# A change to a kernel

A Trainium2 kernel in raw Bass. Each change is traced through the code before it is run; then its result is given, and at the end why.

## The inputs

From the reference program:

~~~python
kernel_name = 'mk_macaron_d1_jaxref_r4_9d2037'
~~~

The reference program's inputs, by name, type and shape:

~~~text
L0_attn_resid: float32 [4, 1024, 256]
L0_attn_norm_w: float32 [256]
L0_attn_skip_w: float32 [512, 256]
L0_attn_in_w: float32 [512, 256]
L0_attn_conv_w: float32 [512, 4]
L0_attn_conv_b: float32 [512]
L0_attn_wd1: float32 [64, 512]
L0_attn_wd2: float32 [512, 64]
L0_attn_wd2_b: float32 [512]
L0_attn_wB: float32 [16, 512]
L0_attn_wC: float32 [16, 512]
L0_attn_A_log: float32 [512, 16]
L0_attn_W_D: float32 [512]
L0_attn_out_w: float32 [256, 512]
L0_ffn_cn_w1: float32 [256, 256]
L0_ffn_cn_b1: float32 [256]
L0_ffn_cn_w2: float32 [256, 128]
L0_ffn_cn_b2: float32 [128]
L0_ffn_cn_w3: float32 [128, 64]
L0_ffn_cn_b3: float32 [64]
L0_ffn_cn_w4: float32 [64, 1]
L0_ffn_cn_b4: float32 [1]
L0_ffn_gc_w1: float32 [256, 128]
L0_ffn_gc_b1: float32 [128]
L0_ffn_gc_w2: float32 [128, 64]
L0_ffn_gc_b2: float32 [64]
L0_ffn_gc_w3: float32 [64, 1]
L0_ffn_gc_b3: float32 [1]
L0_ffn_adaptive_range: float32 [1]
~~~

## The kernel

This version passes the check below. Parts that the changes do not touch are left out, as marked.

~~~python
from contextlib import ExitStack
import concourse.bass as bass
from concourse import mybir
F32 = mybir.dt.float32
BF16 = mybir.dt.bfloat16
F32R = mybir.dt.float32r
ALU = mybir.AluOpType
ACT = mybir.ActivationFunctionType
AX = mybir.AxisListType
P = 128
BATCH, SEQ, DIM = 4, 1024, 256
INNER, STATE, RANK, TAPS = 512, 16, 64, 4
EPS = 1e-5
KD = DIM // P
KE = INNER // P
TILES = BATCH * SEQ // P
BT = SEQ // P
BANK = 512
HALVES = SEQ // BANK
XROWS = RANK + 2 * STATE
H3 = 64
CYCLES = 3
# ... lines 23 to 38 left out
    def __init__(self, engine, sem):
        self.engine, self.sem, self.count = engine, sem, 0
    def __call__(self, instruction):
        self.count += 1
        instruction.then_inc(self.sem, 1)
        self.engine.wait_ge(self.sem, self.count)
def ffn(nc, mem, name, load_sem, store, measured, measure_next):
    STEPS = CYCLES * BATCH
    HEAD, TAIL = -1, STEPS
    x_tok, w256, w128, w64 = mem["x_tok"], mem["w256"], mem["w128"], mem["w64"]
    ident = mem["ident"]
    HB = BT // HALVES
    STACK = 34
    AB_RING = 3
    def batch(s):
        return s // (2 * CYCLES) * 2 + s % 2
    def cycle(s):
        return s % (2 * CYCLES) // 2
    def step(b, c):
        return b // 2 * 2 * CYCLES + 2 * c + b % 2
    BESIDE = [
        (HEAD, 0, "T", 0, 0, HEAD, 0), (HEAD, 0, "T", 0, 1, HEAD, 0),
        (HEAD, 0, "A", 0, 0, HEAD, 0), (HEAD, 0, "A", 0, 1, 0, 1),
        (0, 0, "B", 0, 0, 0, 2), (0, 1, "B", 0, 1, 0, 2), (0, 2, "g", 0, 0, 0, 3),
        (0, 3, "T", 1, 0, 0, 4), (0, 3, "g", 0, 1, 0, 4), (0, 3, "T", 1, 1, 0, 4),
        (1, 0, "A", 1, 0, 1, 0), (1, 0, "g", 0, 2, 1, 0), (1, 1, "A", 1, 1, 1, 1),
        (1, 2, "B", 1, 0, 1, 3), (1, 2, "g", 1, 0, 1, 3), (1, 3, "B", 1, 1, 1, 4), (1, 3, "g", 1, 1, 1, 4),
        (2, 0, "g", 1, 2, 2, 1), (2, 0, "T", 2, 0, 2, 1), (2, 1, "T", 2, 1, 2, 2), (2, 2, "A", 2, 0, 2, 3),
        (2, 3, "A", 2, 1, 3, 1),
        (3, 0, "B", 2, 0, 3, 1), (3, 1, "B", 2, 1, 3, 2), (3, 2, "T", 3, 0, 3, 3), (3, 3, "T", 3, 1, 4, 1),
        (4, 0, "A", 3, 0, 4, 1), (4, 0, "g", 2, 0, 4, 1), (4, 1, "A", 3, 1, 4, 2), (4, 1, "g", 2, 1, 4, 2),
        (4, 2, "g", 2, 2, 4, 3),
        (5, 0, "g", 3, 0, 5, 1), (5, 1, "g", 3, 1, 5, 2), (5, 1, "B", 3, 0, 5, 2), (5, 2, "g", 3, 2, 5, 3),
        (6, 0, "C", 0, 0, None, None), (6, 1, "B", 3, 1, 6, 2), (7, 0, "C", 1, 0, None, None),
        (11, 3, "C", 2, 0, None, None), (TAIL, 1, "C", 3, 0, None, None),
    ]
    USES = [w[2:5] for w in BESIDE]
    PAIR_OF = {use: 2 + n if n < 2 else n % 2 for n, use in enumerate(USES)}
    def coupled(s, h):
        return (batch(s) // 2 * 2 * (CYCLES - 1) + cycle(s) * 2 + s % 2) * HALVES + h + 1
    def turned(s, h):
        return (batch(s) * HALVES) + h + 1 if cycle(s) == 0 else None
    with ExitStack() as ctx:
        sb = lambda n, s, d=F32: ctx.enter_context(nc.sbuf_tensor(f"{name}_{n}", s, d))
        sem = lambda n: ctx.enter_context(nc.semaphore(f"{name}_{n}"))
        pair = [ctx.enter_context(nc.psum_tensor(f"{name}_pair{i}", [P, 2, BANK], F32)) for i in range(4)]
        stats = sb("stats", [P, TILES, 6])
        moments = mem["moments"]
        std = sb("std", [P, TILES])
        rstd = sb("rstd", [P, TILES])
        z_tok = sb("z_tok", [P, TILES, DIM])
# ... lines 90 to 99 left out
        g2 = sb("g2", [H3, BATCH])
        gt = sb("gt", [P, BATCH])
        constant = sb("constant", [P, BATCH])
        base = sb("base", [P, BATCH])
        slope = sb("slope", [P, 1])
        half_b4 = sb("half_b4", [P, 2])
        h1 = sb("h1", [P, KD, SEQ])
        h2 = sb("h2", [P, SEQ])
        h3 = sb("h3", [P, BANK])
        coef = sb("coef", [P, 12, BT])
        stats_ready, moments_ready, std_ready, rstd_ready = sem("stats"), sem("moments"), sem("std"), sem("rstd")
        z_ready, total_ready, base_ready, constants = sem("zr"), sem("totalr"), sem("baser"), sem("constants")
        beside_done, beside_read = sem("beside"), sem("besider")
        l2_done, l3_done, l4_done = sem("l2"), sem("l3"), sem("l4")
        h1_ready, h2_ready, h3_ready, th_ready = sem("h1r"), sem("h2r"), sem("h3r"), sem("thr")
        coupling, scaled, a_ready = sem("coupling"), sem("scaled"), sem("ar")
        part_ready, b_ready = sem("partr"), sem("br")
        kept = [[sem(f"kept{i}{h}") for h in range(HALVES)] for i in range(2)]
        coef_read, coef_part, coef_ready = sem("coefread"), sem("coefpart"), sem("coefr")
        first_added, first_act, added, stored = sem("first"), sem("firsta"), sem("added"), sem("stored")
        block = ctx.enter_context(nc.Block())
        ALONE = 2
        def w(t, table, key, k=None):
            o, n = table[key]
            return t[:, k, o:o + n] if k is not None else t[:, o:o + n]
        def done_count(use):
            return USES.index(use) + 1
        def wait_read(engine, use):
            before = USES[:USES.index(use) + 1]
            of_c = sum(u[0] == "C" for u in before)
            if use[0] == "C":
                engine.wait_ge(coef_read, of_c)
            else:
                engine.wait_ge(beside_read, len(before) - of_c)
        def wait_kept(engine, s, h):
            engine.wait_ge(kept[batch(s) % 2][h], 16 * (batch(s) // 2 * (CYCLES - 1) + cycle(s) + 1))
        def half(h):
            return slice(h * BANK, (h + 1) * BANK)
        def over_m(t):
            return t.unsqueeze(1).to_broadcast([P, KD, BANK])
        def wait_added(engine, b):
            engine.wait_ge(added, (b + 1) * BT * 2)
        @block.vector
        def _(dve):
            chain = Chain(dve, base_ready)
            def moments_of(batches):
                if batches[0] in measured:
                    return
                for b in batches:
                    if load_sem is not None:
                        dve.wait_ge(load_sem["x"], b + 1)
                    for t in range(b * BT, (b + 1) * BT):
                        last = nc.vector.bn_stats(stats[:, t, :], x_tok[:, t, :])
                last.then_inc(stats_ready, 1)
                dve.wait_ge(stats_ready, stats_count[batches] - len(measured))
                for b in batches:
                    for t in range(b * BT, (b + 1) * BT):
                        last = nc.vector.bn_aggr(moments[:, t, :], stats[:, t, :])
                last.then_inc(moments_ready, 1)
            stats_count = {(0,): 1, (1,): 2, (2, 3): 3}
            def invert(batches):
                ts = slice(batches[0] * BT, (batches[-1] + 1) * BT)
                dve.wait_ge(std_ready, stats_count[batches])
                nc.vector.reciprocal(rstd[:, ts], std[:, ts]).then_inc(rstd_ready, 1)
                dve.wait_ge(rstd_ready, stats_count[batches])
            def normalise(b):
                for t in range(BT):
                    o = b * BT + t
                    nc.vector.tensor_scalar(z_tok[:, o, :], x_tok[:, o, :], moments[:, o, 0:1], rstd[:, o:o + 1],
                                            ALU.subtract, ALU.mult).then_inc(z_ready, 1)
            def sum_up(b):
                wait_read(dve, ("T", b, 1))
                nc.vector.tensor_reduce(total[:, :, b:b + 1], z[:, b % 2].unsqueeze(2), AX.X, ALU.add)\
                    .then_inc(total_ready, 1)
            def coupling_base(b):
                wait_read(dve, ("g", b, 2))
                one = slice(b, b + 1)
                chain(nc.vector.tensor_scalar(constant[:, one], gt[:, one], w(w128, W128, "ar"), 0.7,
                                              ALU.mult, ALU.mult))
                chain(nc.vector.tensor_scalar(base[:, one], constant[:, one], 0.1, None, ALU.add))
            def update(s, h):
                b, n = batch(s), coupled(s, h)
                c = cpl[:, b % 2, half(h)]
                dve.wait_ge(th_ready, s * HALVES + h + 1)
                nc.vector.tensor_scalar(c, c, slope[:, 0:1], base[:, b:b + 1], ALU.mult, ALU.add).then_inc(coupling, 1)
                dve.wait_ge(coupling, n)
                if cycle(s) == 0:
                    wait_read(dve, ("B", b, h))
                    if b >= 2:
                        dve.wait_ge(h1_ready, (step(b - 2, 1) + 1) * 4)
                        dve.wait_ge(a_ready, coupled(step(b - 2, 1), h))
                    to, other = a1[:, b % 2, :, half(h)], a[:, b % AB_RING, :, half(h)]
                else:
                    dve.wait_ge(b_ready, turned(step(b, 0), h))
                    dve.wait_ge(a_ready, coupled(step(b, 0), h))
                    dve.wait_ge(h1_ready, (step(b, 0) + 1) * 4)
                    to, other = a[:, b % AB_RING, :, half(h)], a1[:, b % 2, :, half(h)]
                nc.vector.tensor_tensor(to, b_[:, b % AB_RING, :, half(h)], over_m(c), ALU.mult).then_inc(scaled, 1)
                dve.wait_ge(scaled, n)
                nc.vector.tensor_tensor(to, to, other, ALU.add).then_inc(a_ready, 1)
            def turn(s):
                b = batch(s)
                if b > 0:
                    dve.wait_ge(b_ready, turned(s, 0) - 1)
                for h in range(HALVES):
                    nc.vector.tensor_tensor(part[:, h], a[:, b % AB_RING, :, half(h)],
                                            over_m(cpl[:, b % 2, half(h)]), ALU.mult).then_inc(part_ready, 1)
                for h in range(HALVES):
                    from_b = b_[:, b % AB_RING, :, half(h)]
                    dve.wait_ge(part_ready, turned(s, h))
                    nc.vector.tensor_tensor(from_b, from_b, part[:, h], ALU.subtract).then_inc(b_ready, 1)
            def coefficients(b):
                ts = slice(b * BT, (b + 1) * BT)
                src = pair[PAIR_OF["C", b, 0]][:, 0, 0:BT * STACK].rearrange("p (t q) -> p t q", q=STACK)
                at = lambda j: coef[:, j, :]
                dve.wait_ge(beside_done, done_count(("C", b, 0)))
                if b > 0:
                    wait_added(dve, b - 1)
                part_base = 4 * b
                for j in range(2):
                    nc.vector.tensor_copy(at(j), src[:, :, 32 + j])
                nc.vector.tensor_scalar(at(2), src[:, :, 0], slope[:, 0:1], base[:, b:b + 1],
                                        ALU.mult, ALU.add).then_inc(coef_read, 1)
                dve.wait_ge(coef_read, b + 1)
                nc.vector.tensor_tensor(at(3), at(0), at(1), ALU.mult)
                nc.vector.tensor_tensor(at(4), at(0), at(1), ALU.add).then_inc(coef_part, 1)
                dve.wait_ge(coef_part, part_base + 1)
                nc.vector.tensor_tensor(at(5), at(2), at(3), ALU.mult)
                nc.vector.tensor_tensor(at(6), at(2), at(4), ALU.mult)
                nc.vector.tensor_tensor(at(0), at(2), at(4), ALU.add).then_inc(coef_part, 1)
                dve.wait_ge(coef_part, part_base + 2)
                nc.vector.tensor_tensor(at(6), at(3), at(6), ALU.add)
                nc.vector.tensor_tensor(at(5), at(0), at(5), ALU.subtract).then_inc(coef_part, 1)
                dve.wait_ge(coef_part, part_base + 3)
                nc.vector.tensor_scalar(at(7), at(6), -0.5, 0.5, ALU.mult, ALU.add).then_inc(coef_part, 1)
                nc.vector.tensor_scalar(at(8), at(5), 0.5, None, ALU.mult)
                nc.vector.tensor_scalar(at(9), at(5), -0.5, None, ALU.mult)
                dve.wait_ge(coef_part, part_base + 4)
                nc.vector.tensor_tensor(at(3), at(7), rstd[:, ts], ALU.mult).then_inc(coef_ready, 1)
                dve.wait_ge(coef_ready, 2 * b + 1)
                nc.vector.tensor_scalar(at(10), at(3), 1.0, None, ALU.add)
                nc.vector.scalar_tensor_tensor(at(11), at(3), -1.0, moments[:, ts, 0], ALU.mult, ALU.mult)\
                    .then_inc(coef_ready, 1)
                dve.wait_ge(coef_ready, 2 * b + 2)
            def finish(b):
                coefficients(b)
                if b == ALONE:
                    for t in range(BT):
                        at = b * BT + t
                        op = nc.vector.scalar_tensor_tensor(x_tok[:, at, :], z_tok[:, at, :], coef[:, 7, t:t + 1],
                                                            x_tok[:, at, :], ALU.mult, ALU.add)
                    op.then_inc(first_added, 1)
                    dve.wait_ge(first_added, 1)
                for t in range(BT):
                    at, c = b * BT + t, slice(t, t + 1)
                    if b != ALONE:
                        dve.wait_ge(first_act, (b - (b > ALONE)) * BT + t + 1)
                    nc.vector.scalar_tensor_tensor(x_tok[:, at, :P], z_tok[:, at, P:], coef[:, 8, c], x_tok[:, at, :P],
                                                   ALU.mult, ALU.add).then_inc(added, 1)
                    nc.vector.scalar_tensor_tensor(x_tok[:, at, P:], z_tok[:, at, :P], coef[:, 9, c], x_tok[:, at, P:],
                                                   ALU.mult, ALU.add).then_inc(added, 1)
            def measure(b):
                wait_added(dve, b)
                for t in range(b * BT, (b + 1) * BT):
                    last = nc.vector.bn_stats(stats[:, t, :], x_tok[:, t, :])
                last.then_inc(stats_ready, 1)
                dve.wait_ge(stats_ready, 4 + b)
                for t in range(b * BT, (b + 1) * BT):
                    nc.vector.bn_aggr(moments[:, t, :], stats[:, t, :])
            moments_of((0,))
# ... lines 270 to 275 left out
            nc.vector.tensor_scalar(half_b4[:, 1:2], w(w128, W128, "gb3"), 0.5, None, ALU.mult)
            nc.vector.tensor_scalar(slope[:, :], w(w128, W128, "ar"), 0.3, None, ALU.mult).then_inc(constants, 1)
            dve.wait_ge(constants, 1)
            moments_of((1,))
            invert((1,))
            normalise(1)
            sum_up(0)
            moments_of((2, 3))
            invert((2, 3))
            normalise(2)
            sum_up(1)
            coupling_base(0)
            for s in range(1, STEPS + 1):
                if cycle(s - 1) < CYCLES - 1:
                    for h in range(HALVES):
                        update(s - 1, h)
                if s == 1:
                    coupling_base(1)
                if cycle(s - 1) == 0:
                    turn(s - 1)
                if s == 1:
                    normalise(3)
                if s in (3, 4):
                    sum_up(s - 1)
                if s in (5, 6):
                    coupling_base(s - 3)
                if s in (6, 7):
                    finish(s - 6)
                if s in (9, 10) and measure_next:
                    measure(s - 9)
            finish(2)
            if measure_next:
                measure(2)
            finish(3)
            if measure_next:
                measure(3)
        @block.tensor
        def _(pe):
            def layer2(s, h):
                pe.wait_ge(h1_ready, s * 4 + h * 2 + 2)
                if s == 0:
                    wait_read(pe, ("T", 0, 0))
                else:
                    pe.wait_ge(h2_ready, (s - 1) * HALVES + h + 1)
                for k in range(KD):
                    last = nc.tensor.matmul(pair[2][:, h, :], w(w256, W256, "w2", k), h1[:, k, half(h)],
                                            start=k == 0, stop=k == KD - 1)
                last.then_inc(l2_done, 1)
            def layer3(s):
                pe.wait_ge(h2_ready, s * HALVES + 2)
                if s == 0:
                    wait_read(pe, ("T", 0, 1))
                else:
                    pe.wait_ge(th_ready, s * HALVES - 1)
                for h in range(HALVES):
                    last = nc.tensor.matmul(pair[3][h * H3:(h + 1) * H3, 0, :], w(w128, W128, "w3"),
                                            h2[:, half(h)], start=True, stop=True)
                last.then_inc(l3_done, 1)
            def layer4(s):
                pe.wait_ge(h3_ready, s + 1)
                if s > 0:
                    pe.wait_ge(th_ready, s * HALVES)
                o = W128["w4"][0]
                for h in range(HALVES):
                    nc.tensor.matmul(pair[3][:, h, :], w128[h * H3:(h + 1) * H3, o:o + P],
                                     h3[h * H3:(h + 1) * H3, :], start=True, stop=True).then_inc(l4_done, 1)
            def work(use):
# ... lines 343 to 347 left out
                if kind == "T":
                    pe.wait_ge(z_ready, b * BT + (n + 1) * HB)
                    for k in range(KD):
                        for i in range(HB):
# ... lines 352 to 365 left out
                elif kind == "C":
                    s = step(b, CYCLES - 1)
                    pe.wait_ge(th_ready, (s + 1) * HALVES)
                    for h in range(HALVES):
                        wait_kept(pe, step(b, CYCLES - 2), h)
                    for t in range(BT):
                        last = nc.tensor.transpose(out[:, 0, t * STACK:(t + 1) * STACK],
# ... lines 373 to 386 left out
                last.then_inc(beside_done, 1)
            def beside(s, place):
                for at in BESIDE:
                    if at[:2] == (s, place):
                        work(at[2:5])
            if load_sem is not None:
                pe.wait_ge(load_sem["ident"], 2)
                pe.wait_ge(load_sem["weights"], 48)
            beside(HEAD, 0)
            for s in range(STEPS):
                beside(s, 0)
                if s > 0:
                    layer3(s - 1)
                beside(s, 1)
                layer2(s, 0)
                if s > 0:
                    layer4(s - 1)
                beside(s, 2)
                layer2(s, 1)
                beside(s, 3)
            layer3(STEPS - 1)
            layer4(STEPS - 1)
            beside(TAIL, 1)
        @block.scalar
        def _(act):
            def deviation(batches, count):
                ts = slice(batches[0] * BT, (batches[-1] + 1) * BT)
                if batches[0] not in measured:
                    act.wait_ge(moments_ready, count - len(measured))
                nc.scalar.activation(std[:, ts], moments[:, ts, 1], ACT.Sqrt, bias=mem["eps"][:, 0:1])\
                    .then_inc(std_ready, 1)
            def gelu1(s, h, m):
                b, o = batch(s), W128["b1"][0] + m
                if cycle(s) == 0:
                    wait_read(act, ("A", b, h))
                    source = a[:, b % AB_RING, m, half(h)]
                else:
                    act.wait_ge(a_ready, coupled(step(b, cycle(s) - 1), h))
                    source = (a1[:, b % 2] if cycle(s) == 1 else a[:, b % AB_RING])[:, m, half(h)]
                if s > 0:
                    act.wait_ge(l2_done, (s - 1) * HALVES + h + 1)
                nc.scalar.activation(h1[:, m, half(h)], source, ACT.Gelu, bias=w128[:, o:o + 1]).then_inc(h1_ready, 1)
            def gelu2(s, h):
                act.wait_ge(l2_done, s * HALVES + h + 1)
                if s > 0:
                    act.wait_ge(l3_done, s)
                nc.scalar.activation(h2[:, half(h)], pair[2][:, h, :], ACT.Gelu, bias=w(w128, W128, "b2"))\
                    .then_inc(h2_ready, 1)
            def gelu3(s):
                act.wait_ge(l3_done, s + 1)
                if s > 0:
                    act.wait_ge(l4_done, s * HALVES)
                nc.scalar.activation(h3[:, :], pair[3][:, 0, :], ACT.Gelu, bias=w(w128, W128, "b3"))\
                    .then_inc(h3_ready, 1)
            def tanh4(s, h):
                b = batch(s)
                act.wait_ge(l4_done, s * HALVES + h + 1)
                ps = slice(0, P)
                to = cpl
                if cycle(s) == CYCLES - 1:
                    ps = slice(0, 32)
                    to = stack
                    if b >= 2:
                        act.wait_ge(beside_done, done_count(("C", b - 2, 0)))
                elif cycle(s) > 0 or b >= 2:
                    before = step(b, 0) if cycle(s) > 0 else step(b - 2, CYCLES - 2)
                    act.wait_ge(a_ready, coupled(before, h))
                    wait_kept(act, before, h)
                    if cycle(s) > 0:
                        act.wait_ge(b_ready, turned(before, h))
                nc.scalar.activation(to[ps, b % 2, half(h)], pair[3][ps, h, :], ACT.Tanh, bias=half_b4[ps, 0:1],
                                     scale=0.5).then_inc(th_ready, 1)
            def finish(b):
                act.wait_ge(coef_ready, 2 * b + 2)
                for t in range(BT):
                    at = b * BT + t
                    nc.scalar.activation(x_tok[:, at, :], x_tok[:, at, :], ACT.Identity, scale=coef[:, 10, t:t + 1],
                                         bias=coef[:, 11, t:t + 1]).then_inc(first_act, 1)
            def read(s, place):
                for at in BESIDE:
                    if at[5:] != (s, place):
                        continue
                    kind, b, n = at[2:5]
                    act.wait_ge(beside_done, done_count(at[2:5]))
                    source, one = pair[PAIR_OF[at[2:5]]], slice(b, b + 1)
                    if kind == "T":
                        if b >= 2:
                            act.wait_ge(beside_done, done_count(("B", b - 2, n)))
                            act.wait_ge(total_ready, b - 1)
                        op = nc.scalar.activation(z[:, b % 2, :, half(n)], source[:, :, :], ACT.Copy)
                    elif kind in ("A", "B"):
                        to = a if kind == "A" else b_
                        if b >= AB_RING and kind == "A":
                            act.wait_ge(h1_ready, step(b - AB_RING, CYCLES - 1) * 4 + 2 * n + 2)
                        elif b >= AB_RING:
                            act.wait_ge(a_ready, coupled(step(b - AB_RING, CYCLES - 2), n))
                        op = nc.scalar.activation(to[:, b % AB_RING, :, half(n)], source[:, :, :], ACT.Copy)
                    elif n == 0:
                        op = nc.scalar.activation(g1[:, one], source[:, 0, 0:1], ACT.Gelu, bias=w(w128, W128, "gb1"),
                                                  scale=1.0 / SEQ)
                    elif n == 1:
                        op = nc.scalar.activation(g2[:, one], source[0:H3, 0, 0:1], ACT.Gelu,
                                                  bias=w64[:, W64["gb2"][0]:][:, 0:1])
                    else:
                        act.wait_ge(constants, 1)
                        op = nc.scalar.activation(gt[:, one], source[:, 0, 0:1], ACT.Tanh, bias=half_b4[:, 1:2],
                                                  scale=0.5)
                    op.then_inc(beside_read, 1)
            deviation((0,), 1)
            read(HEAD, 0)
            deviation((1,), 2)
            if load_sem is not None:
                act.wait_ge(load_sem["weights"], 48)
            for s in range(STEPS):
                read(s, 0)
                gelu1(s, 0, 0)
                gelu1(s, 0, 1)
                read(s, 1)
                if s > 0:
                    gelu3(s - 1)
                gelu1(s, 1, 0)
                gelu1(s, 1, 1)
                read(s, 2)
                if s == 0:
                    deviation((2, 3), 3)
                gelu2(s, 0)
                if s > 0:
                    tanh4(s - 1, 0)
                    tanh4(s - 1, 1)
                read(s, 3)
                gelu2(s, 1)
                read(s, 4)
                if s in (6, 7):
                    finish(s - 6)
            gelu3(STEPS - 1)
            tanh4(STEPS - 1, 0)
            tanh4(STEPS - 1, 1)
            finish(3)
        @block.sync
        def _(sp):
            if load_sem is not None:
                for b in range(BATCH):
                    sp.wait_ge(load_sem[f"x{b}"], 16)
                    sp.sem_inc(load_sem["x"], 1)
            for s in range(STEPS):
                if cycle(s) < CYCLES - 1:
                    for h in range(HALVES):
                        b, row = batch(s), 32 + cycle(s)
                        sp.wait_ge(coupling, coupled(s, h))
                        if b >= 2:
                            sp.wait_ge(beside_done, done_count(("C", b - 2, 0)))
                        sp.dma_start(stack[row:row + 1, b % 2, half(h)], cpl[0:1, b % 2, half(h)])\
                            .then_inc(kept[b % 2][h], 16)
            if store is not None:
                for b in range(BATCH):
                    wait_added(sp, b)
                    ts = slice(b * BT, (b + 1) * BT)
                    sp.dma_start(store[:, ts, :], x_tok[:, ts, :]).then_inc(stored, 16)
                sp.wait_ge(stored, BATCH * 16)
            if load_sem is not None:
                sp.wait_ge(load_sem["late_weights"], 32)
def setup(nc, mem, load_sem, ins):
    x_tok = mem["x_tok"]
# ... lines 550 to 552 left out
        def _(sp):
            for b in range(BATCH):
                if b == 1:
                    sp.wait_ge(load_sem["weights"], 48)
                sp.dma_start(x_tok[:, b * BT:(b + 1) * BT, :], ins["x"][:, b * BT:(b + 1) * BT, :])\
                    .then_inc(load_sem[f"x{b}"], 16)
            sp.dma_start(mem["w256"][:, :, :first], ins["w256"][:, :, :first]).then_inc(load_sem["late_weights"], 16)
            sp.dma_start(mem["w512"][...], ins["w512"]).then_inc(load_sem["late_weights"], 16)
        @block.scalar
        def _(act):
            act.dma_start(mem["w256"][:, :, first:], ins["w256"][:, :, first:]).then_inc(load_sem["weights"], 16)
            for n in ("w128", "w64"):
                act.dma_start(mem[n][...], ins[n]).then_inc(load_sem["weights"], 16)
        @block.vector
        def _(dve):
            nc.vector.memset(mem["eps"][:, :], EPS)
        @block.gpsimd
        def _(pool):
            nc.gpsimd.memset(mem["ident"][:, :], 0.0).then_inc(load_sem["ident"], 1)
            pool.wait_ge(load_sem["ident"], 1)
            nc.gpsimd.affine_select(out=mem["ident"][:, :], in_=mem["ident"][:, :], compare_op=ALU.not_equal,
                                    fill=1.0, base=0, pattern=[[-1, P]], channel_multiplier=1)\
                .then_inc(load_sem["ident"], 1)
def mamba(nc, mem, bc_rows):
    x_tok, w256, w512, w64, w128 = mem["x_tok"], mem["w256"], mem["w512"], mem["w64"], mem["w128"]
    ident, eps = mem["ident"], mem["eps"]
    HT = BANK // P
    SEGS = BATCH * HALVES
    N = STATE
    PASS = N
    UNITS = 2 * PASS
    TOTAL = SEGS * UNITS
    POOL_N = (0, 2, 5, 7, 10, 12)
    U_RING, ROW_RING, HC_RING, POOL_RING = 4, 3, 3, 2
    WEIGH_LAG = 3
    ADD_LAG = 3
    PLACES = {
# ... lines 590 to 596 left out
    AT = {
# ... lines 598 to 613 left out
    def due(k, kind):
        return [c for c, t in enumerate(AT[kind]) if t == k]
    def core(i):
        return 0 <= i < SEGS
    def prep(i):
        return 0 <= i + 1 < SEGS
    def turns(i):
        return 0 <= i + 2 < SEGS
    def puts_out(i):
        return i >= 1
    def by_pool(K):
        return K % PASS in POOL_N
    def pool_before(K):
        return sum(by_pool(j) for j in range(K))
    def dve_before(K):
        return K - pool_before(K)
    def exists(i, kind):
        return {"out": puts_out(i), "skip": core(i), "turn": turns(i)}.get(kind, prep(i))
    def bank_name(i, kind, c, index):
        if i < 0 and kind in ("in", "dt"):
            return "a", c // 2, c % 2
        return "work", index % 2
    PLAN = []
# ... lines 637 to 640 left out
        for at, kind, c, part in sorted(here, key=lambda w: (w[0], order.index(w[1]), w[2], w[3])):
            PLAN.append((i, at, kind, c, part))
    USES = [(i, kind, c) for i, at, kind, c, part in PLAN if part == 0]
    BANK_OF = {use: bank_name(*use, n) for n, use in enumerate(USES)}
    def former(use):
        before = [u for u in USES[:USES.index(use)] if BANK_OF[u] == BANK_OF[use]]
        return before[-1] if before else None
    def released(use):
        i, kind, c = use
        p = i + 1
        return {"turn": ("xn", 2 * p + c + 3), "out": ("out_there", 2 * (i - 1) + c + 1), "in": ("conv", KE * p + c + 1),
                "xproj": ("proj", p + 1), "dt": ("step", KE * p + c + 1), "skip": ("gated", KE * i + c + 1)}[kind]
    with ExitStack() as ctx:
        sb = lambda n, s, d=F32: ctx.enter_context(nc.sbuf_tensor(f"m_{n}", s, d))
        ps = lambda n, s: ctx.enter_context(nc.psum_tensor(f"m_{n}", s, F32))
        sem = lambda n: ctx.enter_context(nc.semaphore(f"m_{n}"))
# ... lines 657 to 690 left out
        S = {n: sem(n) for n in (
# ... lines 692 to 697 left out
        def bank_of(use):
            name = BANK_OF[use]
            return a_bank[name[1]][:, name[2], :] if name[0] == "a" else w_bank[name[1]][:, :]
        def col(key, c, n=1):
            o = W512[key][0]
            return w512[:, c, o:o + n]
        def row_there(engine, which, K):
            q = K // 2
            engine.wait_ge(S[f"{which}{q % ROW_RING}"], 16 * (q // ROW_RING + 1))
        @block.sync
        def _(sp):
            for i in range(-1, SEGS):
                for r in range(PASS):
                    if core(i):
                        q = i * PASS + r
                        source = 2 * r % STATE
                        if q >= ROW_RING:
                            freed = 2 * (q - ROW_RING) + 2
                            sp.wait_ge(S["u"], freed)
                        if r == 0:
                            sp.wait_ge(S["bc_stored"], 16 * (i + 1))
                        sp.dma_start(brow[:, q % ROW_RING, :, :],
                                     bc_rows[i % 2, STATE + source:STATE + source + 2, :].unsqueeze(0)
                                     .to_broadcast([P, 2, BANK])).then_inc(S[f"brow{q % ROW_RING}"], 16)
                        if q >= ROW_RING:
                            sp.wait_ge(S["hc"], 2 * dve_before(freed))
                            sp.wait_ge(S["hc_pool"], pool_before(freed))
                        sp.dma_start(crow[:, q % ROW_RING, :, :],
                                     bc_rows[i % 2, source:source + 2, :].unsqueeze(0)
                                     .to_broadcast([P, 2, BANK])).then_inc(S[f"crow{q % ROW_RING}"], 16)
                    if prep(i) and r == 9:
                        sp.wait_ge(S["proj"], i + 2)
                        sp.dma_start(bc_rows[(i + 1) % 2], proj[RANK:XROWS, :]).then_inc(S["bc_stored"], 16)
        @block.scalar
        def _(act):
            nc.scalar.activation(root[:, :], moments[:, :, 1], ACT.Sqrt, bias=eps[:, 0:1]).then_inc(S["root"], 1)
            act.wait_ge(S["square"], 2)
            nc.scalar.activation(root[:, :], square[:, :], ACT.Sqrt, bias=eps[:, 0:1]).then_inc(S["root"], 1)
            o = W512["A_log"][0]
            nc.scalar.activation(expA[:, :, :], w512[:, :, o:o + STATE], ACT.Exp).then_inc(S["expA"], 1)
# ... lines 738 to 741 left out
            def decay(K, j):
# ... lines 743 to 752 left out
                nc.scalar.activation(a_bank[K % 2][:, j, :], delta[:, i % 2, c, :], ACT.Exp,
                                     scale=negA[:, c, n:n + 1]).then_inc(S["a"], 1)
            def keep_carry(K):
                n, c = K % PASS, 2 * (K % UNITS // PASS)
                if by_pool(K):
                    act.wait_ge(S["scan"], 2 * K + 2)
                    source = hid[:, pool_before(K) % POOL_RING, :, BANK - 1]
                else:
                    act.wait_ge(S["hc"], 2 * dve_before(K) + 2)
                    source = a_bank[K % 2][:, :, BANK - 1]
                nc.scalar.activation(carry[:, n, c:c + 2], source, ACT.Copy).then_inc(S["carry"], 1)
            def work_there(use):
                act.wait_ge(S["work_done"], USES.index(use) + 1)
                return bank_of(use)
            def standardise(p, g, to, scale, bias, signal):
                for t in (2 * g, 2 * g + 1):
                    at = p * HT + t
                    op = nc.scalar.activation(x_tok[:, at, :] if to is None else to[:, t, :], x_tok[:, at, :],
                                              ACT.Identity, scale=scale[:, at:at + 1], bias=bias[:, at:at + 1])
                op.then_inc(S[signal], 1)
            def turn(i, k):
                p = i + 2
                for g in due(k, "xn_tok"):
                    if g == 0 and p == 0:
                        act.wait_ge(S["rstd"], 6)
                    standardise(p, g, xn_tok, scale_n, shift_n, "xn_tok")
                for c in due(k, "xn"):
                    b = work_there((i, "turn", c))
                    for d in range(KD):
                        o = W128["norm"][0] + d
                        op = nc.scalar.activation(xn[:, p % 2, d, c * 2 * P:(c + 1) * 2 * P],
                                                  b[:, d * 2 * P:(d + 1) * 2 * P], ACT.Copy, scale=w128[:, o:o + 1])
                    op.then_inc(S["xn"], 1)
                for g in due(k, "z"):
                    standardise(p, g, None, scale_z, shift, "z")
            def prepare(i, k):
# ... lines 789 to 812 left out
                for c in due(k, "step"):
                    b = work_there((i, "dt", c))
                    nc.scalar.activation(delta[:, ph, c, :], b, ACT.Identity, bias=col("dt_b", c)).then_inc(S["step"], 1)
                if due(k, "softplus"):
                    act.wait_ge(S["step"], (p + 1) * KE)
                    nc.scalar.activation(delta[:, ph], delta[:, ph], ACT.Softplus).then_inc(S["delta"], 1)
            def gate_half(i, c):
                b = work_there((i, "skip", c))
                if c == 0:
                    act.wait_ge(S["out_added"], 2 * i)
                if c >= 2:
                    act.wait_ge(S["gated"], i * KE + c - 1)
                nc.scalar.activation(th[:, c % 2, :], b, ACT.Tanh, scale=0.5).then_inc(S["tanh_s"], 1)
            def take_out(i, c):
                b = work_there((i, "out", c))
                act.wait_ge(S["gated"], i * KE)
                nc.scalar.activation(th[:, c, :], b, ACT.Copy).then_inc(S["out_there"], 1)
# ... lines 830 to 845 left out
        def _(pool):
            def drive(K):
                i, n, q = K // UNITS, K % PASS, K % UNITS // PASS
                if n == 0:
                    pool.wait_ge(S[f"dx{q}"], i + 1)
                if n % 2 == 0:
                    row_there(pool, "brow", K)
                if K >= U_RING:
                    pool.wait_ge(S["scan"], 2 * (K - U_RING) + 2)
                nc.gpsimd.tensor_tensor(
                    u[:, K % U_RING, :, :], dx[:, i % 2, 2 * q:2 * q + 2, :],
                    brow[:, K // 2 % ROW_RING, K % 2, :].unsqueeze(1).to_broadcast([P, 2, BANK]),
                    ALU.mult).then_inc(S["u"], 1)
            def weigh(K):
                before = pool_before(K)
                pool.wait_ge(S["scan"], 2 * K + 2)
                row_there(pool, "crow", K)
                if before >= POOL_RING:
                    pool.wait_ge(S["y_pool"], before - POOL_RING + 1)
                nc.gpsimd.tensor_tensor(
                    hc_pool[:, before % POOL_RING, :, :], hid[:, before % POOL_RING, :, :],
                    crow[:, K // 2 % ROW_RING, K % 2, :].unsqueeze(1).to_broadcast([P, 2, BANK]),
                    ALU.mult).then_inc(S["hc_pool"], 1)
            def take_in(p, g):
                cs = slice(2 * g, 2 * g + 2)
                pool.wait_ge(S["delta"], p + 1)
                nc.gpsimd.tensor_tensor(dx[:, p % 2, cs], delta[:, p % 2, cs], x[:, p % 2, cs], ALU.mult)\
                    .then_inc(S[f"dx{g}"], 1)
            def out_add(i, g):
                pool.wait_ge(S["out_there"], 2 * (i - 1) + g + 1)
                pool.wait_ge(S["z"], 2 * i)
                at = (i - 1) * HT + 2 * g
                nc.gpsimd.tensor_tensor(x_tok[:, at:at + 2, :], x_tok[:, at:at + 2, :],
                                        th[:, g, :].rearrange("p (a d) -> p a d", d=DIM),
                                        ALU.add).then_inc(S["out_added"], 1)
            for K in range(-UNITS, TOTAL + UNITS):
                i, k = K // UNITS, K % UNITS
                if core(i):
                    drive(K)
                if 0 <= K - WEIGH_LAG < TOTAL and by_pool(K - WEIGH_LAG):
                    weigh(K - WEIGH_LAG)
                for g in due(k, "out_add") if puts_out(i) else ():
                    out_add(i, g)
                for g in due(k, "dx") if prep(i) else ():
                    take_in(i + 1, g)
# ... lines 891 to 929 left out
            def weigh(K, j):
                before = dve_before(K)
                if j == 0:
                    row_there(dve, "crow", K)
                    if before >= HC_RING:
                        dve.wait_ge(S["y_dve"], before - HC_RING + 1)
                dve.wait_ge(S["scan"], 2 * K + j + 1)
                nc.vector.tensor_tensor(hc[:, before % HC_RING, j, :], a_bank[K % 2][:, j, :],
                                        crow[:, K // 2 % ROW_RING, K % 2, :], ALU.mult).then_inc(S["hc"], 1)
            def finish(g):
                i, q = g // 2, g % 2
                dve.wait_ge(S["y_dve"], dve_before((g + 1) * PASS))
                dve.wait_ge(S["y_pool"], pool_before((g + 1) * PASS))
                dve.wait_ge(S["gated"], i * KE + 2 * q + 2)
                for j in range(2):
                    nc.vector.scalar_tensor_tensor(gate[:, 2 * q + j, :], y_bank[:, j, :], 0.5, gate[:, 2 * q + j, :],
                                                   ALU.mult, ALU.mult).then_inc(S["y"], 1)
# ... lines 947 to 973 left out
            def gate_skip(i, c):
                if c == 0 and puts_out(i):
                    dve.wait_ge(S["out_there"], 2 * i)
                dve.wait_ge(S["tanh_s"], i * KE + c + 1)
                nc.vector.scalar_tensor_tensor(gate[:, c, :], th[:, c % 2, :], 1.0, bank_of((i, "skip", c)),
                                               ALU.add, ALU.mult).then_inc(S["gated"], 1)
# ... lines 980 to 1041 left out
            def feed_through(g):
                if g > 0:
                    pe.wait_ge(S["y"], 2 * g)
                i, q = g // 2, g % 2
                for j in range(2):
                    nc.tensor.matmul(y_bank[:, j, :], diag_d[:, 2 * q + j, :], x[:, i % 2, 2 * q + j, :],
                                     start=True, stop=False)
            def add_up(K):
                if by_pool(K):
                    before, ring, source, signal = pool_before(K), POOL_RING, hc_pool, "y_pool"
                    pe.wait_ge(S["hc_pool"], before + 1)
                else:
                    before, ring, source, signal = dve_before(K), HC_RING, hc, "y_dve"
                    pe.wait_ge(S["hc"], 2 * before + 2)
                for j in range(2):
                    op = nc.tensor.matmul(y_bank[:, j, :], ident[:, :], source[:, before % ring, j, :],
                                          start=False, stop=K % PASS == PASS - 1)
                op.then_inc(S[signal], 1)
# ... lines 1060 to 1070 left out
def build(nc, x_in, w256_in, w512_in, w128_in, w64_in, out):
    with ExitStack() as ctx:
        sb = lambda n, s, d=F32: ctx.enter_context(nc.sbuf_tensor(n, s, d))
        mem = {
            "x_tok": sb("x_tok", [P, TILES, DIM]),
# ... lines 1076 to 1083 left out
        load_sem = {n: ctx.enter_context(nc.semaphore(f"load_{n}")) for n in (
# ... lines 1085 to 1093 left out
        mamba(nc, mem, nc.dram_tensor("bc_rows", [2, 2 * STATE, BANK], F32, kind="Internal").ap())
        ffn(nc, mem, "f2", None, out.rearrange("b (t p) d -> p (b t) d", p=P), measured=(0, 1),
            measure_next=False)
def kernel(**inputs):
# ... lines 1098 to 1121 left out
    args = [nc.dram_tensor(n, v.shape, mybir.dt.from_np(v.dtype), kind="ExternalInput").ap()
            for n, v in arrays.items()]
    out = nc.dram_tensor("out", arrays["x_in"].shape, F32, kind="ExternalOutput").ap()
# ... lines 1125 to 1127 left out
~~~

## The check

Each version is built for the chip and then run in the instruction-level simulator with its race detector on. The run must end, and the outputs must be finite and agree with the reference within bounds. A version can fail by a data race, a semaphore race, a deadlock, NaN or inf, wrong values, a read of memory that it has not written, or a refusal by the build. The simulator fills memory that was never written with NaN and refuses most reads of bytes that still belong to an earlier tile.

## Change 1, to the kernel above

~~~diff
--- before.py
+++ after.py
@@ -50,32 +50,33 @@
     HB = BT // HALVES
     STACK = 34
     AB_RING = 3
+    ORDER = [(0, 0), (1, 0), (0, 1), (1, 1), (0, 2), (2, 0), (1, 2), (3, 0), (2, 1), (3, 1), (2, 2), (3, 2)]
     def batch(s):
-        return s // (2 * CYCLES) * 2 + s % 2
+        return ORDER[s][0]
     def cycle(s):
-        return s % (2 * CYCLES) // 2
+        return ORDER[s][1]
     def step(b, c):
-        return b // 2 * 2 * CYCLES + 2 * c + b % 2
+        return ORDER.index((b, c))
     BESIDE = [
         (HEAD, 0, "T", 0, 0, HEAD, 0), (HEAD, 0, "T", 0, 1, HEAD, 0),
         (HEAD, 0, "A", 0, 0, HEAD, 0), (HEAD, 0, "A", 0, 1, 0, 1),
-        (0, 0, "B", 0, 0, 0, 2), (0, 1, "B", 0, 1, 0, 2), (0, 2, "g", 0, 0, 0, 3),
-        (0, 3, "T", 1, 0, 0, 4), (0, 3, "g", 0, 1, 0, 4), (0, 3, "T", 1, 1, 0, 4),
-        (1, 0, "A", 1, 0, 1, 0), (1, 0, "g", 0, 2, 1, 0), (1, 1, "A", 1, 1, 1, 1),
-        (1, 2, "B", 1, 0, 1, 3), (1, 2, "g", 1, 0, 1, 3), (1, 3, "B", 1, 1, 1, 4), (1, 3, "g", 1, 1, 1, 4),
+        (0, 0, "B", 0, 0, 0, 2), (0, 1, "B", 0, 1, 0, 3), (0, 3, "g", 0, 0, 0, 4),
+        (0, 4, "T", 1, 0, 0, 5), (0, 4, "g", 0, 1, 0, 5), (0, 4, "T", 1, 1, 0, 5),
+        (1, 0, "A", 1, 0, 1, 0), (1, 0, "g", 0, 2, 1, 0), (1, 1, "A", 1, 1, 1, 2),
+        (1, 2, "B", 1, 0, 1, 3), (1, 3, "g", 1, 0, 1, 4), (1, 4, "g", 1, 1, 1, 5), (1, 4, "B", 1, 1, 2, 1),
         (2, 0, "g", 1, 2, 2, 1), (2, 0, "T", 2, 0, 2, 1), (2, 1, "T", 2, 1, 2, 2), (2, 2, "A", 2, 0, 2, 3),
-        (2, 3, "A", 2, 1, 3, 1),
-        (3, 0, "B", 2, 0, 3, 1), (3, 1, "B", 2, 1, 3, 2), (3, 2, "T", 3, 0, 3, 3), (3, 3, "T", 3, 1, 4, 1),
-        (4, 0, "A", 3, 0, 4, 1), (4, 0, "g", 2, 0, 4, 1), (4, 1, "A", 3, 1, 4, 2), (4, 1, "g", 2, 1, 4, 2),
-        (4, 2, "g", 2, 2, 4, 3),
-        (5, 0, "g", 3, 0, 5, 1), (5, 1, "g", 3, 1, 5, 2), (5, 1, "B", 3, 0, 5, 2), (5, 2, "g", 3, 2, 5, 3),
-        (6, 0, "C", 0, 0, None, None), (6, 1, "B", 3, 1, 6, 2), (7, 0, "C", 1, 0, None, None),
-        (11, 3, "C", 2, 0, None, None), (TAIL, 1, "C", 3, 0, None, None),
+        (3, 0, "A", 2, 1, 3, 1), (3, 2, "B", 2, 0, 3, 3), (3, 3, "g", 2, 0, 3, 4),
+        (4, 0, "B", 2, 1, 4, 1), (4, 0, "g", 2, 1, 4, 1), (4, 2, "T", 3, 0, 4, 3), (4, 2, "g", 2, 2, 4, 3),
+        (4, 4, "T", 3, 1, 5, 1),
+        (5, 0, "A", 3, 0, 5, 1), (5, 2, "A", 3, 1, 5, 3),
+        (6, 0, "C", 0, 0, None, None), (6, 0, "B", 3, 0, 6, 1), (6, 2, "g", 3, 0, 6, 3), (6, 4, "g", 3, 1, 7, 0),
+        (7, 0, "g", 3, 2, 7, 1), (7, 0, "B", 3, 1, 7, 1),
+        (8, 0, "C", 1, 0, None, None), (11, 4, "C", 2, 0, None, None), (TAIL, 1, "C", 3, 0, None, None),
     ]
     USES = [w[2:5] for w in BESIDE]
     PAIR_OF = {use: 2 + n if n < 2 else n % 2 for n, use in enumerate(USES)}
     def coupled(s, h):
-        return (batch(s) // 2 * 2 * (CYCLES - 1) + cycle(s) * 2 + s % 2) * HALVES + h + 1
+        return sum(c < CYCLES - 1 for _, c in ORDER[:s]) * HALVES + h + 1
     def turned(s, h):
         return (batch(s) * HALVES) + h + 1 if cycle(s) == 0 else None
     with ExitStack() as ctx:
@@ -106,7 +107,7 @@
         h1 = sb("h1", [P, KD, SEQ])
         h2 = sb("h2", [P, SEQ])
         h3 = sb("h3", [P, BANK])
-        coef = sb("coef", [P, 12, BT])
+        coef = sb("coef", [P, 2, 12, BT])
         stats_ready, moments_ready, std_ready, rstd_ready = sem("stats"), sem("moments"), sem("std"), sem("rstd")
         z_ready, total_ready, base_ready, constants = sem("zr"), sem("totalr"), sem("baser"), sem("constants")
         beside_done, beside_read = sem("beside"), sem("besider")
@@ -118,7 +119,7 @@
         coef_read, coef_part, coef_ready = sem("coefread"), sem("coefpart"), sem("coefr")
         first_added, first_act, added, stored = sem("first"), sem("firsta"), sem("added"), sem("stored")
         block = ctx.enter_context(nc.Block())
-        ALONE = 2
+        ALONE = (0, 1)
         def w(t, table, key, k=None):
             o, n = table[key]
             return t[:, k, o:o + n] if k is not None else t[:, o:o + n]
@@ -211,10 +212,10 @@
             def coefficients(b):
                 ts = slice(b * BT, (b + 1) * BT)
                 src = pair[PAIR_OF["C", b, 0]][:, 0, 0:BT * STACK].rearrange("p (t q) -> p t q", q=STACK)
-                at = lambda j: coef[:, j, :]
+                at = lambda j: coef[:, b % 2, j, :]
                 dve.wait_ge(beside_done, done_count(("C", b, 0)))
-                if b > 0:
-                    wait_added(dve, b - 1)
+                if b >= 2:
+                    wait_added(dve, b - 2)
                 part_base = 4 * b
                 for j in range(2):
                     nc.vector.tensor_copy(at(j), src[:, :, 32 + j])
@@ -241,23 +242,23 @@
                 nc.vector.scalar_tensor_tensor(at(11), at(3), -1.0, moments[:, ts, 0], ALU.mult, ALU.mult)\
                     .then_inc(coef_ready, 1)
                 dve.wait_ge(coef_ready, 2 * b + 2)
-            def finish(b):
-                coefficients(b)
-                if b == ALONE:
-                    for t in range(BT):
-                        at = b * BT + t
-                        op = nc.vector.scalar_tensor_tensor(x_tok[:, at, :], z_tok[:, at, :], coef[:, 7, t:t + 1],
-                                                            x_tok[:, at, :], ALU.mult, ALU.add)
-                    op.then_inc(first_added, 1)
-                    dve.wait_ge(first_added, 1)
+            def add_straight(b):
+                for t in range(BT):
+                    at = b * BT + t
+                    op = nc.vector.scalar_tensor_tensor(x_tok[:, at, :], z_tok[:, at, :], coef[:, b % 2, 7, t:t + 1],
+                                                        x_tok[:, at, :], ALU.mult, ALU.add)
+                op.then_inc(first_added, 1)
+            def add_across(b):
+                if b in ALONE:
+                    dve.wait_ge(first_added, b + 1)
                 for t in range(BT):
                     at, c = b * BT + t, slice(t, t + 1)
-                    if b != ALONE:
-                        dve.wait_ge(first_act, (b - (b > ALONE)) * BT + t + 1)
-                    nc.vector.scalar_tensor_tensor(x_tok[:, at, :P], z_tok[:, at, P:], coef[:, 8, c], x_tok[:, at, :P],
-                                                   ALU.mult, ALU.add).then_inc(added, 1)
-                    nc.vector.scalar_tensor_tensor(x_tok[:, at, P:], z_tok[:, at, :P], coef[:, 9, c], x_tok[:, at, P:],
-                                                   ALU.mult, ALU.add).then_inc(added, 1)
+                    if b not in ALONE:
+                        dve.wait_ge(first_act, (b - len(ALONE)) * BT + t + 1)
+                    nc.vector.scalar_tensor_tensor(x_tok[:, at, :P], z_tok[:, at, P:], coef[:, b % 2, 8, c],
+                                                   x_tok[:, at, :P], ALU.mult, ALU.add).then_inc(added, 1)
+                    nc.vector.scalar_tensor_tensor(x_tok[:, at, P:], z_tok[:, at, :P], coef[:, b % 2, 9, c],
+                                                   x_tok[:, at, P:], ALU.mult, ALU.add).then_inc(added, 1)
             def measure(b):
                 wait_added(dve, b)
                 for t in range(b * BT, (b + 1) * BT):
@@ -283,30 +284,38 @@
             moments_of((2, 3))
             invert((2, 3))
             normalise(2)
+            normalise(3)
             sum_up(1)
             coupling_base(0)
             for s in range(1, STEPS + 1):
+                ending = {6: 0, 8: 1}.get(s)
+                if ending is not None:
+                    coefficients(ending)
+                    add_straight(ending)
+                if s == 2:
+                    coupling_base(1)
                 if cycle(s - 1) < CYCLES - 1:
                     for h in range(HALVES):
                         update(s - 1, h)
-                if s == 1:
-                    coupling_base(1)
+                if ending is not None:
+                    add_across(ending)
                 if cycle(s - 1) == 0:
                     turn(s - 1)
-                if s == 1:
-                    normalise(3)
-                if s in (3, 4):
-                    sum_up(s - 1)
-                if s in (5, 6):
-                    coupling_base(s - 3)
-                if s in (6, 7):
-                    finish(s - 6)
+                if s == 2:
+                    sum_up(2)
+                if s == 5:
+                    coupling_base(2)
+                    sum_up(3)
+                if s == 7:
+                    coupling_base(3)
                 if s in (9, 10) and measure_next:
                     measure(s - 9)
-            finish(2)
+            coefficients(2)
+            add_across(2)
+            coefficients(3)
             if measure_next:
                 measure(2)
-            finish(3)
+            add_across(3)
             if measure_next:
                 measure(3)
         @block.tensor
@@ -398,12 +407,13 @@
                 if s > 0:
                     layer3(s - 1)
                 beside(s, 1)
-                layer2(s, 0)
                 if s > 0:
                     layer4(s - 1)
                 beside(s, 2)
+                layer2(s, 0)
+                beside(s, 3)
                 layer2(s, 1)
-                beside(s, 3)
+                beside(s, 4)
             layer3(STEPS - 1)
             layer4(STEPS - 1)
             beside(TAIL, 1)
@@ -460,8 +470,8 @@
                 act.wait_ge(coef_ready, 2 * b + 2)
                 for t in range(BT):
                     at = b * BT + t
-                    nc.scalar.activation(x_tok[:, at, :], x_tok[:, at, :], ACT.Identity, scale=coef[:, 10, t:t + 1],
-                                         bias=coef[:, 11, t:t + 1]).then_inc(first_act, 1)
+                    nc.scalar.activation(x_tok[:, at, :], x_tok[:, at, :], ACT.Identity, scale=coef[:, b % 2, 10, t:t + 1],
+                                         bias=coef[:, b % 2, 11, t:t + 1]).then_inc(first_act, 1)
             def read(s, place):
                 for at in BESIDE:
                     if at[5:] != (s, place):
@@ -499,28 +509,28 @@
                 act.wait_ge(load_sem["weights"], 48)
             for s in range(STEPS):
                 read(s, 0)
+                if s > 0:
+                    gelu3(s - 1)
                 gelu1(s, 0, 0)
                 gelu1(s, 0, 1)
                 read(s, 1)
+                read(s, 2)
                 if s > 0:
-                    gelu3(s - 1)
+                    tanh4(s - 1, 0)
+                    tanh4(s - 1, 1)
                 gelu1(s, 1, 0)
                 gelu1(s, 1, 1)
-                read(s, 2)
+                read(s, 3)
                 if s == 0:
                     deviation((2, 3), 3)
                 gelu2(s, 0)
-                if s > 0:
-                    tanh4(s - 1, 0)
-                    tanh4(s - 1, 1)
-                read(s, 3)
+                read(s, 4)
                 gelu2(s, 1)
-                read(s, 4)
-                if s in (6, 7):
-                    finish(s - 6)
+                read(s, 5)
             gelu3(STEPS - 1)
             tanh4(STEPS - 1, 0)
             tanh4(STEPS - 1, 1)
+            finish(2)
             finish(3)
         @block.sync
         def _(sp):
~~~

### Trace

1. The hunks in order.
 - Step functions: `ORDER` replaces the formulas of `batch`, `cycle`, `step`. `BESIDE` is rewritten, with places up to 4 for PE and 5 for ACT, so `USES` and `PAIR_OF` (PSUM pairs 0 and 1) change. `coupled` becomes a count over `ORDER`.
 - `coef` gains a leading 2, and `ALONE` becomes `(0, 1)`.
 - `coefficients` uses slot `b % 2` and waits `added` of b-2.
 - `finish` on DVE splits into `add_straight` and `add_across`.
 - The DVE main loop moves `normalise(3)`, `sum_up`, `coupling_base` and the endings.
 - PE: `layer4(s-1)` goes before `layer2(s, 0)`, and places are renumbered.
 - ACT: `coef` indices change. `gelu3(s-1)` now precedes `gelu1(s, 0, *)` and `read(s, 1)`. `tanh4` precedes `gelu1(s, 1, *)`. `finish(2)`, `finish(3)` come at the end.

2. Step numbering. `ORDER` gives s=0 (0,0), 1 (1,0), 2 (0,1), 3 (1,1), 4 (0,2), 5 (2,0), 6 (1,2), 7 (3,0), 8 (2,1), 9 (3,1), 10 (2,2), 11 (3,2). Each (b, c) occurs once, so `ORDER.index` is defined. `coupled(s, 0)` is 1, 3, 5, 7 for s=0..3, 9 for s=5, 11 for s=7, 13 for s=8, 15 for s=9. DVE calls `update` in that order with h inside, so `coupling`, `scaled` and `a_ready` match. `turned` stays at 2b+h+1, and batches turn in order 0, 1, 2, 3. Counts agree.

3. Are `kept` targets still reached in order? For parity 0 the DMAs are (0,0), (0,1), (2,0), (2,1), targets 16, 32, 48, 64. `tanh4` of (0,1) waits `kept` of (0,0) before the next value exists, and `tanh4(5)` takes `before = step(0, 1)` and waits 32. The two DMAs of a semaphore are never in flight together. Closed by `wait_kept(act, before, h)`.

4. Does `cpl[:, 0]` survive until its readers finish? `tanh4(5)` overwrites it for batch 2. It waits `a_ready` at `coupled(2, h)` and `kept`. Step 4, cycle 2 of batch 0, writes `stack` and not `cpl`. `turn(0)` read `cpl` before `b_ready`, which `tanh4(2)` waited for. No open reader.

5. `coef` with two slots: batch 2 reuses slot 0 and waits `added` for batch 0; batch 3 waits for batch 1. In `add_across`, batch 2 waits `first_act` 1..8 and batch 3 waits 9..16. ACT `finish(2)`, `finish(3)` produce them in that order. `first_added` is 1 then 2. The extra memory is 12*8*4 = 384 bytes per partition, small; the allocations cannot all be seen.

6. Does `coupling_base` still precede the first `update` of its batch? Batch 1 is set at s=2 before `update(1, h)`. Batch 2 is set at s=5, used at s=6. Batch 3 is set at s=7, used at s=8. Yes. Signal counts: `sum_up` runs 0, 1, 2, 3, so `total_ready` stays in batch order.

7. PSUM pairs. `PAIR_OF` is `n % 2` for n >= 2. The new indices are: 2 A00, 3 A01, 4 B00, 5 B01, 6 g00, 7 T10, 8 g01, 9 T11, 10 A10, 11 g02, 12 A11, 13 B10, 14 g10, 15 g11, 16 B11, 17 g12, 18 T20, 19 T21, 20 A20, 21 A21, 22 B20, 23 g20. Before the change 15 was B11 and 16 was g11, so B11 moved onto pair 0. ACT read places are monotone along the list, so `beside_read` counts name the right uses.

8. What must PE wait for before refilling a pair? The first lines of `work` (343 to 347) are left out. The reuse of two pairs needs the read of use n-2, which is what `wait_read` counts. That requirement follows from the printed pair assignment: without it PE would overwrite a bank that ACT has yet to copy.

9. First trips with that requirement. s=0: B00 needs A00, read at (HEAD, 0). B01 at (0, 1) needs A01, read at (0, 1), after only `gelu1(0, 0, *)`. g00 at (0, 3) needs B00, read at (0, 2). T10 at (0, 4) needs B01, read at (0, 3). T11 needs T10, read at (0, 5); ACT reaches it after `gelu2(0, 1)`, whose `layer2(0, 1)` PE has issued. s=1: A10 and g02 need reads at (0, 5). A11 needs A10, read at (1, 0). B10 needs g02. g10 at (1, 3) needs A11, read at (1, 2). g11 at (1, 4) needs B10 and g10, read at (1, 3) and (1, 4), both before `gelu2(1, 1)`. B11 needs g10. All progress.

10. s=2, PE. `beside(2, 0)` runs `(2, 0, "g", 1, 2, 2, 1)` and `(2, 0, "T", 2, 0, 2, 1)`, both before `layer3(s - 1)`. g12 is on pair 1 after g11, read at (1, 5): it goes. T20, index 18, is on pair 0 after B11, index 16. B11's entry is now `(1, 4, "B", 1, 1, 2, 1)`, so ACT reads it at (2, 1). T20 needs `beside_read` 17.

11. s=2, ACT. `read(2, 0)` matches no entry. The next line is `gelu3(s - 1)`, i.e. `gelu3(1)`, with `act.wait_ge(l3_done, s + 1)`, target 2. `l3_done` is 1 after `layer3(0)` in PE trip 1. The second increment is `layer3(1)`, in PE trip 2 after `beside(2, 0)`. `read(2, 1)` is behind `gelu3(1)` in ACT's own program.

12. Can anything else free it? `beside_read` is incremented only in `read`, on ACT. Before `read(2, 1)` its count is 16 (indices 0..15). `l3_done` is incremented only in `layer3`, on PE. So PE waits in T20 for 17, and ACT waits in `gelu3(1)` for 2. The cycle does not depend on timing. In the earlier version index 16 was g11, read at (1, 4), and `read(s, 1)` stood before `gelu3`, so neither half existed.

13. Are other place-0 uses like that? A21 at (3, 0) needs T21, read at (2, 2). B21 at (4, 0) needs B20, read at (3, 3). A30 at (5, 0) needs g22, read at (4, 3). C0 at (6, 0) needs A30, B30 needs A31, both read in trip 5. At (7, 0), g32 needs g31, read at (7, 0) ahead of `gelu3(6)`, and B31 needs the same. C1 at (8, 0) needs g32, read at (7, 1). Only T20 at (2, 0) is caught.

14. Weighing. The reordered counters, `cpl`, `kept` and `coef` hold. The certain fault, given a wait for the former reader of a pair inside `work`, is the PE/ACT cycle in trip 2: T20 before `layer3(1)`, B11's copy after `gelu3(1)`. Were that wait absent, the same place would be a race on pair 0, but a passing kernel with two reused pairs speaks for the wait. The forecast is a hang.

Verdict before the run: it deadlocks (chance of passing: 6 in 100).

### Result

The version deadlocked.

~~~text
DeadlockException: Deadlock detected!
simulate(): machine quiescent with 7 timeline(s) still parked — deadlock:
  Core 0: PE waits for ACT, ACT waits for PE.
  Core 0: PE is stuck at I-805 (EventSemaphore, just before kernel.py:361): f1_besider (Sem117) is 16 and must be >= 17. ACT I-1220 (Activation, kernel.py:493) would add 1, but comes 6 instructions after I-1211, where ACT is stuck; 19 more instructions would add to it.
  Core 0: ACT is stuck at I-1211 (EventSemaphore, just before kernel.py:449): f1_l3 (Sem119) is 1 and must be >= 2. PE I-817 (Matmult, kernel.py:340) would add 1, but comes 11 instructions after I-805, where PE is stuck; 10 more instructions would add to it.
  Core 0: DVE is stuck at I-240 (TensorScalarPtr, kernel.py:178): f1_besider (Sem117) is 16 and must be >= 18. ACT I-1220 (Activation, kernel.py:493) would add 1, but comes 6 instructions after I-1211, where ACT is stuck; 19 more instructions would add to it.
  Core 0: PL is stuck at I-1640 (EventSemaphore, just before kernel.py:882): barrier_Pool_Activation_PE_DVE_SP_gather (Sem96) is 0 and must be >= 4. ACT I-1631 (Drain, just before kernel.py:743) would add 1, but comes 236 instructions after I-1211, where ACT is stuck; 11 more instructions would add to it.
  Core 0: SP is stuck at I-1591 (DMACopy, kernel.py:548): f1_coupling (Sem125) is 2 and must be >= 3. DVE I-245 (TensorScalarPtr, kernel.py:185) would add 1, but comes 3 instructions after I-240, where DVE is stuck; 13 more instructions would add to it.
~~~

## Trying a fix

Steps 10 to 12 found it: PE's `f1_besider` target 17 at I-805 is T20 waiting for B11's copy, held by ACT's `f1_l3` target 2 at I-1211, `gelu3(1)`. DVE's 18 is `coupling_base(1)`, a follower. B11's copy must precede that wait.

~~~diff
--- before.py
+++ after.py
@@ -64,5 +64,5 @@
         (0, 4, "T", 1, 0, 0, 5), (0, 4, "g", 0, 1, 0, 5), (0, 4, "T", 1, 1, 0, 5),
         (1, 0, "A", 1, 0, 1, 0), (1, 0, "g", 0, 2, 1, 0), (1, 1, "A", 1, 1, 1, 2),
-        (1, 2, "B", 1, 0, 1, 3), (1, 3, "g", 1, 0, 1, 4), (1, 4, "g", 1, 1, 1, 5), (1, 4, "B", 1, 1, 2, 1),
+        (1, 2, "B", 1, 0, 1, 3), (1, 3, "g", 1, 0, 1, 4), (1, 4, "g", 1, 1, 1, 5), (1, 4, "B", 1, 1, 1, 5),
         (2, 0, "g", 1, 2, 2, 1), (2, 0, "T", 2, 0, 2, 1), (2, 1, "T", 2, 1, 2, 2), (2, 2, "A", 2, 0, 2, 3),
         (3, 0, "A", 2, 1, 3, 1), (3, 2, "B", 2, 0, 3, 3), (3, 3, "g", 2, 0, 3, 4),
~~~

B11 is issued in PE trip 1 after g10's copy at (1, 4), so `read(1, 5)` can take it before `gelu3(1)`. List order, pairs and counts stay unchanged. The later place-0 uses have earlier copies: A30 needs g22 from (4, 3), although T31 is copied only at (5, 1). If the left-out part of `work` makes A30 await T31, another cycle follows; a hidden race is also possible. Passing is likely. Chance of passing: 83 in 100.

The patched version passed the check.

The run bears out that moving B11's copy to (1, 5) ends the cycle, and that A30, whose wait in `work` is left out, does not hang on T31's copy at (5, 1); it was not run on a chip. The patch cures the fault and keeps `gelu3(s - 1)` first. It gives up B11's later place: `gelu3(1)` and `gelu1(2, 0, *)` now come after that copy. T31's copy also waits for the next trip, but by the pair assignment no use ahead of that trip's `layer3` needs it. The try's "must" holds only while T20 stays ahead of `layer3(1)`: placing T20 after `layer3(1)` would also break this cycle.

## Why change 1 failed

The rule comes from the code: each queue runs in program order, so two waits close a cycle when the increment that each engine waits for stands behind the other engine's wait. Before the change the use two places ahead of T20 was copied in its own trip, and `read(s, 1)` stood before `gelu3(s - 1)`. A chip would hang too, since unsatisfiable semaphore waits are a cause of hangs that the Trainium skill's "Debugging Trainium Hangs" lists; not run there.

The trace in hindsight. The forecast was right, and for the real cause. Steps 10 to 12 decided it, and they hold. Step 8 rested on left-out lines of `work`; the message confirms the wait for the former copy there, so the alternative race of step 14 falls away. The recounted indices (16 B11, 17 g12, 18 T20) fit the message. Steps 2 to 6, on counters, `kept`, `cpl` and `coef`, lie partly beyond the stall in the failing run; the patched version keeps `ORDER`, both `coef` slots and all of `BESIDE` but one read place, and passes.

To carry over. When a change reorders waits on one engine and moves PSUM reads to later places, for each refill find the copy that frees the pair, and check that the reading engine waits, ahead of that copy, for nothing that depends, directly or through another engine, on what the refilling engine issues after the refill.
